# A change to a kernel

A Trainium2 kernel in raw Bass. Each change is traced through the code before it is run; then its result is given, and at the end why.

## The inputs

The reference program's inputs, by name, type and shape:

~~~text
x: float32 [8, 128, 256]
ctx_2048: float32 [8, 128, 256]
L0_attn_wq: float32 [256, 2048]
L0_attn_wk: float32 [256, 2048]
L0_attn_wv: float32 [256, 2048]
L0_attn_conv_q: float32 [4, 2048]
L0_attn_conv_k: float32 [4, 2048]
L0_attn_conv_v: float32 [4, 2048]
L0_attn_wfa: float32 [256, 128]
L0_attn_wfb: float32 [128, 16]
L0_attn_wb: float32 [256, 16]
L0_attn_wga: float32 [256, 128]
L0_attn_wgb: float32 [128, 2048]
L0_attn_a_log: float32 [16]
L0_attn_dt_bias: float32 [16]
L0_attn_o_norm_w: float32 [128]
L0_attn_wo: float32 [2048, 256]
L0_attn_ln1_w: float32 [256]
L0_attn_ln2_w: float32 [256]
L0_attn_w_gate: float32 [256, 1024]
L0_attn_w_up: float32 [256, 1024]
L0_attn_w_down: float32 [1024, 256]
L0_xattn_gamma: float32 []
L0_ffn_w_router: float32 [64, 256]
L0_ffn_w_gate: float32 [64, 256, 192]
L0_ffn_w_up: float32 [64, 256, 192]
L0_ffn_w_down: float32 [64, 192, 256]
L0_ffn_w_sh_gate: float32 [256, 192]
L0_ffn_w_sh_up: float32 [256, 192]
L0_ffn_w_sh_down: float32 [192, 256]
~~~

## The kernel

This version passes the check below. Parts that the changes do not touch are left out, as marked.

~~~python
from contextlib import ExitStack
import concourse.bass as bass
from concourse import mybir
ACT = mybir.ActivationFunctionType
ALU = mybir.AluOpType
F32 = mybir.dt.float32
BF16 = mybir.dt.bfloat16
F16 = mybir.dt.float16
U32 = mybir.dt.uint32
AX_X = mybir.AxisListType.X
P = 128
B = 8
D = 256
KD = D // P
TOK = B * P
H = 16
HALF = TOK // 2
I1 = 1024
NI = I1 // P
XH = 8
XD = P // XH
E = 64
K4 = 4
C = 32
ROW = D + E
SLOTS = E * C
I2 = 192
IH = I2 // 2
GRP = P // C
NG = E // GRP
RING = 7
XG = 4
QB = 32
NQ = P // QB
LOGQ = 5
CONST = {}
# ... lines 37 to 42 left out
NCONST = _at
HT_CONV, HT_G, HT_SB, HT = 0, 12, 12 + B, 12 + 2 * B
def constant_table(np):
# ... lines 46 to 49 left out
    def put(name, v):
        a, b = CONST[name]
        t[:, a:b] = v
# ... lines 53 to 61 left out
    put("ones", 1.0)
    put("iota", np.arange(E).reshape(NG, GRP).T.reshape(1, E))
    put("ranks", np.arange(C)[None, :])
    put("token", r + 1 + P * np.arange(B)[None, :])
# ... lines 66 to 68 left out
def need(eng, sem, count):
    if not isinstance(count, int) or count > 0:
        eng.wait_ge(sem, count)
def clear_semaphores(nc, sems):
    numbers = sorted(s.num for s in sems)
    runs, start = [], 0
    for i in range(1, len(numbers) + 1):
        if i == len(numbers) or numbers[i] != numbers[i - 1] + 1:
            runs.append(range(numbers[start], numbers[i - 1] + 1))
            start = i
    with nc.Block() as block:
        @block.sync
        def _(sp):
            for run in runs:
                sp.sem_clear(run)
class Room:
    def __init__(self, arena, start):
        self.arena, self.at = arena, start
# ... lines 87 to 100 left out
def halves(v):
    return v.rearrange("p b t -> p (b t)")
def build_prepare(nc, a, fixed, room, ps):
# ... lines 104 to 121 left out
    def const(name):
        return consts[:, CONST[name][0]:CONST[name][1]]
# ... lines 124 to 129 left out
    with ExitStack() as ctx:
        def sem(name):
            made.append(ctx.enter_context(nc.semaphore(name)))
            return made[-1]
# ... lines 134 to 141 left out
        def _(sp):
# ... lines 143 to 150 left out
            sp.dma_start(dtb, a["dt_bias"].partition_broadcast(P)).then_inc(w_in, 16)
            with nc.allow_non_contiguous_dma(reason="256 single weights, feature on partition"):
                for k in range(KD):
                    sp.dma_start(ln1[:, k:k + 1], a["ln1_w"].rearrange("(k p o) -> k p o", p=P, o=1)[k]).then_inc(w_in, 16)
            sp.dma_start(fixed["onw"], a["o_norm_w"].rearrange("(p o) -> p o", o=1)).then_inc(w_in, 16)
        W_ALL = 16 * 12
# ... lines 157 to 252 left out
def build_delta(nc, a, fixed, room, ps, wo, wo_in):
    consts, hT, lowg, heads, o_all = fixed["consts"], fixed["hT"], fixed["lowg"], fixed["heads"], fixed["o_all"]
    onw, mhalf = fixed["onw"], fixed["mhalf"]
    HB = B // 2
    SB = P // 2
    STEPS = 2
    def const(name):
        return consts[:, CONST[name][0]:CONST[name][1]]
    def half_words(*shape):
        n = 1
        for s in shape:
            n *= s
        v = room.take(n // 2).bitcast(F16)
        return v.rearrange("p (a b) -> p a b", b=shape[-1]) if len(shape) == 2 else v
# ... lines 267 to 298 left out
    def over_b(v, n):
        return v.unsqueeze(1).broadcast_to([P, B, n])
    def bank(v, n):
        return v[:, n * HB:(n + 1) * HB, :]
    def cols(v, n):
        return halves(v)[:, n * HALF:(n + 1) * HALF]
    made = []
    with ExitStack() as ctx:
        def sem(name):
            made.append(ctx.enter_context(nc.semaphore(name)))
            return made[-1]
        def sem2(name):
            return [sem(f"{name}{n}") for n in range(2)]
# ... lines 312 to 334 left out
        def all_bodies(body):
            for h in range(-1, H + 2):
                body(h, h % 2, h < H - 1, 0 <= h < H, 0 < h <= H, h > 1)
        @block.sync
        def _(sp):
            def load(dst, name, x, arrived):
                sp.dma_start(dst, a[name].rearrange("(k p) (h c) -> h p k c", p=P, c=P)[x]).then_inc(arrived, 16)
            def load_gate(x):
                sp.dma_start(wg, a["wgb"].rearrange("p (h c) -> h p c", c=P)[x]).then_inc(wg_in, 16)
            def more(x):
                return not isinstance(x, int) or x < H
# ... lines 346 to 375 left out
            def project(dst, w, n):
                for k in range(KD):
                    last = nc.tensor.matmul(cols(dst, n), w[:, k, :], hT[:, k, n * HALF:(n + 1) * HALF],
                                            start=(k == 0), stop=(k == KD - 1))
                return last
            def each(dst, lhs, rhs, some=range(B)):
                for b in some:
                    last = nc.tensor.matmul(dst[:, b, :], lhs(b), rhs(b), start=True, stop=True)
                return last
            def transposed(dst, src, some=range(B)):
                for b in some:
                    last = nc.tensor.transpose(dst[:, b, :], src(b), ident)
                return last
            def tiles(dst, lhs, rhs):
                for b in range(B):
                    for q in range(NQ):
                        s = slice(q * QB, (q + 1) * QB)
                        last = nc.tensor.matmul(dst[s, b, :], lhs[s, b, :], rhs[s, b, :], start=True, stop=True,
                                                tile_position=(q * QB, q * QB))
                return last
            def pairs(dst, dq, lhs, rhs, lq):
                for b in range(B):
                    for q in (0, 2):
                        i, o = slice((lq + q) * QB, (lq + q + 1) * QB), slice((dq + q) * QB, (dq + q + 1) * QB)
                        last = nc.tensor.matmul(dst[o, b, :], lhs[i, b, :], rhs[i, b, :], start=True, stop=True,
                                                tile_position=((lq + q) * QB, (dq + q) * QB))
                return last
# ... lines 403 to 405 left out
                def qk():
                    need(pe, gsilu_made, h - 1)
                    pe.wait_ge(qsilu_made, h + 1)
                    each(pb, lambda b: kp[:, b, :], lambda b: conv_q[:, b, :]).then_inc(qk_done, 1)
                def k_proj():
                    pe.wait_ge(wk_in, 16 * f + 16)
                    need(pe, lt_made, f)
                    project(pa, wk, 0)
                    project(pa, wk, 1).then_inc(kproj_done, 1)
                def q_proj(n):
                    if n == 0:
                        pe.wait_ge(wq_in, 16 * f + 16)
                        need(pe, pt_made, f)
                    last = project(pb, wq, n)
                    if n == 1:
                        last.then_inc(qproj_done, 1)
                def v_proj(n):
                    if n == 0:
                        pe.wait_ge(wv_in, 16 * h + 16)
                        if front:
                            pe.wait_ge(kconv_made, 3 * f + 3)
                        else:
                            pe.wait_ge(lt_made, h + 1)
                    last = project(pa, wv, n)
                    if n == 1:
                        last.then_inc(vproj_done, 1)
                def gate_proj(n):
                    if n == 0:
                        pe.wait_ge(wg_in, 16 * s + 16)
                        if front:
                            pe.wait_ge(kp_made, f + 1)
                        elif middle:
                            pe.wait_ge(pt_made, h + 1)
                        else:
                            need(pe, gsilu_made, s)
                    last = nc.tensor.matmul(cols(pb, n), wg, lowg[:, n * HALF:(n + 1) * HALF], start=True, stop=True)
                    if n == 1:
                        last.then_inc(gproj_done, 1)
                def cx(k):
                    if k == 1:
                        pe.wait_ge(ltc_made, h + 1)
                        need(pe, z6_made, h)
                    pe.wait_ge(x_made, 5 * h + k)
                    pe.nop(nofuse=True)
                    tiles(yc, ltc, xc).then_inc(cx_done, 1)
                def dz(k):
                    pe.wait_ge(yx_made, 5 * h + k)
                    pe.nop(nofuse=True)
                    tiles(dzc, yx, zc).then_inc(dz_done, 1)
                def turn_half(src, n, done):
                    for b in range(HB):
                        last = nc.tensor.transpose(turned[:, b, :], src[:, n * HB + b, :], ident)
                    last.then_inc(done, 1)
                def k_T(n):
                    if n == 0:
                        pe.wait_ge(ksilu_made, f + 1)
                        need(pe, qsum_made, 2 * f)
                    else:
                        pe.wait_ge(ksum_made, 2 * f + 1)
                    turn_half(conv_k, n, kT_done)
                def q_T(n):
                    if n == 0:
                        pe.wait_ge(qsilu_made, f + 1)
                        pe.wait_ge(ksum_made, 2 * f + 2)
                    else:
                        pe.wait_ge(qsum_made, 2 * f + 1)
                    turn_half(conv_q, n, qT_done)
                def rk_rows():
                    pe.wait_ge(rk_made, f + 1)
                    pe.wait_ge(qconv_made, 3 * f + 3)
                    transposed(pb, lambda b: rk[:, b:b + 1].broadcast_to([P, P])).then_inc(rkrep_done, 1)
                def v_T():
                    pe.wait_ge(vsilu_made, h + 1)
                    transposed(pa, lambda b: conv_v[:, b, :]).then_inc(vt_done, 1)
                def decay():
                    pe.wait_ge(gm_made, f + 1)
                    if middle:
                        pe.wait_ge(vp_made, h + 1)
                    else:
                        pe.wait_ge(kconv_made, 3 * f + 3)
                    for n in range(2):
                        last = nc.tensor.matmul(cols(pa, n), const("strict"), cols(gm, n), start=True, stop=True)
                    last.then_inc(diff_done, 1)
                def kk():
                    pe.wait_ge(kp_made, f + 1)
                    pe.wait_ge(dec_made, f + 1)
                    each(pa, lambda b: kp[:, b, :], lambda b: kp[:, b, :]).then_inc(kk_done, 1)
                def some(n):
                    return range(n * HB, (n + 1) * HB)
                def xr(n):
                    pe.wait_ge(z6_made, s + 1)
                    pe.wait_ge(v16_made, s + 1)
                    need(pe, head_made[n], s)
                    each(pd, lambda b: z7[other][:, b, :], lambda b: v16[:, b, :], some(n)).then_inc(xr_done[n], 1)
                def lu(step, n):
                    pe.wait_ge(u_made[n], 3 * s + step + 1)
                    each(pd, lambda b: lt[other][:, b, :], lambda b: u[:, b, :], some(n)).then_inc(lu_done[n], 1)
                def correct(step, n):
                    pe.wait_ge(r_made[n], 2 * s + step + 1)
                    each(pd, lambda b: z7[other][:, b, :], lambda b: r16[:, b, :], some(n)).then_inc(xr_done[n], 1)
                def outputs(n):
                    pe.wait_ge(u_made[n], 3 * s + 3)
                    each(pd, lambda b: pt[other][:, b, :], lambda b: u[:, b, :], some(n)).then_inc(o_done[n], 1)
                def o_T(n):
                    pe.wait_ge(ot_made[n], t + 1)
                    transposed(pd, lambda b: ot[:, b, :], some(n)).then_inc(ott_done[n], 1)
# ... lines 512 to 604 left out
            def squares(n, t):
                act.wait_ge(o_done[n], t + 1)
                for b in range(n * HB, (n + 1) * HB):
                    last = nc.scalar.activation(ot[:, b, :], pd[:, b, :], ACT.Square, accum_out=o_sum[:, b:b + 1])
                last.then_inc(osum_made[n], 1)
# ... lines 610 to 612 left out
                def u_copy(n):
                    act.wait_ge(xr_done[n], 3 * s + 1)
                    need(act, o_done[n], s)
                    nc.scalar.activation(bank(u, n), bank(pd, n), ACT.Copy).then_inc(u_made[n], 1)
                def squares_of(sums, done, made, freed, n):
                    act.wait_ge(done, 2 * f + n + 1)
                    if n == 0:
                        need(act, freed[0], freed[1])
                    for b in range(HB):
                        last = nc.scalar.activation(scrap[:, n * HB + b, :], turned[:, b, :], ACT.Square,
                                                    accum_out=sums[:, n * HB + b:n * HB + b + 1])
                    last.then_inc(made, 1)
                def k_squares(n):
                    squares_of(k_sum, kT_done, ksum_made, (rk_made, f), n)
                def q_squares(n):
                    squares_of(q_sum, qT_done, qsum_made, (rq_step, 4 * f), n)
# ... lines 629 to 705 left out
            def tap(conv, src, taps, tap0_made, conv_made, x, shift):
                if shift == 1:
                    dve.wait_ge(tap0_made, x + 1)
                else:
                    dve.wait_ge(conv_made, 3 * x + shift - 1)
                nc.vector.scalar_tensor_tensor(conv[:, :, shift:], src[:, :, :P - shift], taps[:, 3 - shift:4 - shift],
                                               conv[:, :, shift:], ALU.mult, ALU.add).then_inc(conv_made, 1)
# ... lines 713 to 715 left out
                def k_tap(shift):
                    tap(conv_k, pa, small[other][:, 4:8], ktap0_made, kconv_made, f, shift)
                def q_tap(shift):
                    tap(conv_q, pb, small[other][:, 0:4], qtap0_made, qconv_made, f, shift)
                def v_tap(shift):
                    tap(conv_v, pa, small[par][:, 8:12], vtap0_made, vconv_made, h, shift)
                def to_x(k):
                    dve.wait_ge(z_step, 6 * h + k + 1)
                    nc.vector.transpose(xc.rearrange("p b j -> p (b j)"), zc.rearrange("p b j -> p (b j)")).then_inc(x_made, 1)
                def level(k):
                    dve.wait_ge(cx_done, 5 * h + k)
                    nc.vector.tensor_tensor(yx, yc, over_b(const("ylevel")[:, (k - 1) * QB:k * QB], QB), ALU.mult).then_inc(yx_made, 1)
                def update(k):
                    dve.wait_ge(dz_done, 5 * h + k)
                    nc.vector.tensor_tensor(zc, zc, dzc, ALU.subtract).then_inc(z_step, 1)
                    to_x(k + 1)
                def normed(n):
                    if n == 0:
                        dve.wait_ge(ro_made, t + 1)
                    nc.vector.tensor_tensor(bank(ot, n), bank(pd, n), ro[:, n * HB:(n + 1) * HB].unsqueeze(2).broadcast_to([P, HB, P]),
                                            ALU.mult).then_inc(ot_made[n], 1)
                def head(n):
                    dve.wait_ge(ott_done[n], t + 1)
                    if n == 0:
                        dve.wait_ge(gsilu_made, t + 1)
                    nc.vector.scalar_tensor_tensor(o_all[:, t, n * HALF:(n + 1) * HALF], cols(pd, n), onw, cols(gates[par], n),
                                                   ALU.mult, ALU.mult).then_inc(head_made[n], 1)
                def residual(step, n):
                    dve.wait_ge(lu_done[n], 2 * s + step + 1)
                    dve.wait_ge(rest_made[n], 2 * s + step + 1)
                    nc.vector.tensor_tensor(bank(r16, n), bank(rest, n), bank(pd, n), ALU.subtract).then_inc(r_made[n], 1)
                def corrected(step, n):
                    dve.wait_ge(xr_done[n], 3 * s + step + 2)
                    nc.vector.tensor_tensor(bank(u, n), bank(u, n), bank(pd, n), ALU.add).then_inc(u_made[n], 1)
# ... lines 750 to 850 left out
                def leave(step, n):
                    pool.wait_ge(u_made[n], 3 * s + step + 1)
                    nc.gpsimd.tensor_tensor(bank(rest, n), bank(vp[other], n), bank(u, n), ALU.subtract).then_inc(rest_made[n], 1)
# ... lines 854 to 898 left out
                    nc.gpsimd.tensor_tensor(gm, dec, over_b(const("before"), P), ALU.mult).then_inc(strict_made, 1)
# ... lines 900 to 915 left out
def build_mlp(nc, a, fixed, room, ps, wo, wo_in):
# ... lines 917 to 931 left out
    with ExitStack() as ctx:
        def sem(name):
            return ctx.enter_context(nc.semaphore(name))
# ... lines 935 to 941 left out
        def _(sp):
            sp.dma_start(w_gate, a["w_gate"].rearrange("(k p) n -> p k n", p=P)).then_inc(w_in, 16)
            sp.dma_start(w_up, a["w_up"].rearrange("(k p) n -> p k n", p=P)).then_inc(w_in, 16)
            sp.dma_start(w_down, a["w_down"].rearrange("(c p) n -> p c n", p=P)).then_inc(w_in, 16)
            sp.dma_start(xr, a["x"].rearrange("b t d -> t b d")).then_inc(x_in, 16)
            with nc.allow_non_contiguous_dma(reason="256 single weights, feature on partition"):
                for k in range(KD):
                    sp.dma_start(ln2[:, k:k + 1], a["ln2_w"].rearrange("(k p o) -> k p o", p=P, o=1)[k]).then_inc(x_in, 16)
        def tok_cols(b):
            return ps[:, b * D:(b + 1) * D]
        def gate_ps(c):
            return ps[:, (c % 2) * 2 * TOK:(c % 2) * 2 * TOK + TOK]
        def up_ps(c):
            return ps[:, (c % 2) * 2 * TOK + TOK:(c % 2) * 2 * TOK + 2 * TOK]
# ... lines 956 to 1025 left out
        def _(pool):
            pool.wait_ge(ms_made, B)
            nc.gpsimd.tensor_scalar(tmp, ms, 1.0 / D, 1e-6, ALU.mult, ALU.add).then_inc(pool_step, 1)
            pool.wait_ge(pool_step, 1)
            nc.gpsimd.tensor_tensor(rms, tmp, fixed["mhalf"].broadcast_to([P, B]), ALU.pow).then_inc(rms_made, 1)
            pool.wait_ge(x_in, 48)
            nc.gpsimd.tensor_tensor(xr, xr, xa, ALU.add).then_inc(xr_made, 1)
def layernorm_stats(nc, dve, pool_like, x, stats, mv, done, step):
    for b in range(B):
        nc.vector.bn_stats(stats[:, b, :], x[:, b, :]).then_inc(step, 1)
    for b in range(B):
        dve.wait_ge(step, b + 1)
        nc.vector.bn_aggr(mv[:, b, :], stats[:, b, :]).then_inc(done, 1)
def gate_up_loads(sp, a, ring, g, slot, arrived):
    wgu = ring["wgu"][slot]
    for j, name in enumerate(("e_gate", "e_up")):
        sp.dma_start(wgu[:, j].rearrange("p e k n -> p e (k n)"),
                     a[name].rearrange("(g e) (p k) n -> g p e (k n)", e=GRP, k=KD)[g]).then_inc(arrived, 16)
def down_load(sp, a, ring, g, slot, arrived):
    wd = ring["wd"][slot]
    sp.dma_start(wd[0:IH].rearrange("p e c n -> p e (c n)"),
                 a["e_down"].rearrange("(g e) (p c) n -> g p e (c n)", e=GRP, c=2)[g]).then_inc(arrived, 16)
LOADS = 3 * 16
def build_cross(nc, a, fixed, room, ps, ring, ring_in):
# ... lines 1050 to 1052 left out
    NJ = XH // 2
# ... lines 1054 to 1066 left out
    def bank(i):
        return ps[:, i * HALF:(i + 1) * HALF]
# ... lines 1069 to 1071 left out
    NU = NJ * 2
    with ExitStack() as ctx:
        def sem(name):
            return ctx.enter_context(nc.semaphore(name))
# ... lines 1076 to 1081 left out
        def ctx_in(b):
            return cb_in[0] if isinstance(b, int) and b < 2 else cb_in[1]
        def sequences(eng, body):
            body(0, 0, False)
            body(1, 1, False)
            with eng.Fori(1, B // 2 - 1) as i:
                body(i * 2, 0, False)
                body(i * 2 + 1, 1, False)
            body(B - 2, 0, False)
            body(B - 1, 1, True)
        @block.sync
        def _(sp):
            sp.dma_start(gam, a["gamma"].partition_broadcast(P)).then_inc(gam_in, 16)
            rows = a["ctx"].rearrange("b p l -> p b l")
            sp.dma_start(cb[:, 0:2, :], rows[:, 0:2, :]).then_inc(cb_in[0], 16)
            sp.dma_start(cb[:, 2:B, :], rows[:, 2:B, :]).then_inc(cb_in[1], 16)
            for g in range(RING):
                gate_up_loads(sp, a, ring, g, g, ring_in[g])
                down_load(sp, a, ring, g, g, ring_in[g])
# ... lines 1101 to 1129 left out
            def scores(b, par, un):
                j, q = un // 2, un % 2
                need(pe, exp_made, NU * b + un - 1)
                nc.tensor.matmul(bank(un % 2), yb[par][:, q * P:(q + 1) * P],
                                 cm[par][:, 2 * j:2 * j + 2, :].rearrange("p o l -> p (o l)"),
                                 start=True, stop=True).then_inc(s_done, 1)
            def ctx_T(b, par):
                pe.wait_ge(ctx_in(b), 16)
                need(pe, cT_made, b)
                for l in range(2):
                    last = nc.tensor.transpose(bank(5)[:, l * P:(l + 1) * P], cb[:, b, l * P:(l + 1) * P], ident)
                last.then_inc(cT_done, 1)
            def transposes(b, un):
                pe.wait_ge(exp_made, NU * b + un + 1)
                need(pe, pT_made, NU * b + un - 1)
                for o in range(2):
                    for l in range(2):
                        last = nc.tensor.transpose(bank(2 + un % 2)[:, (2 * o + l) * P:(2 * o + l + 1) * P],
                                                   pr[un % 2][:, o, l * P:(l + 1) * P], ident)
                last.then_inc(pT_done, 1)
            def values(b, par, un):
                j, q = un // 2, un % 2
                pe.wait_ge(pT_made, NU * b + un + 1)
                if un == 0:
                    pe.wait_ge(cT_made, b + 1)
                    need(pe, ret_made, b)
                for o in range(2):
                    for l in range(2):
                        last = nc.tensor.matmul(res_ps[:, q, 2 * j + o, :], prT[un % 2][:, o, l, :], cT[par][:, l, 2 * j + o, :],
                                                start=(l == 0), stop=(l == 1))
                last.then_inc(res_done, 1)
            def result_T(b):
                pe.wait_ge(ret_made, b + 1)
                need(pe, x2_made, b)
                for q in range(2):
                    last = nc.tensor.transpose(rT_ps[:, q * P:(q + 1) * P], ret[:, q].rearrange("p h c -> p (h c)"), ident)
                last.then_inc(rT_done, 1)
            def start(b, par):
                pe.wait_ge(yb_made, b + 1)
                pe.wait_ge(cm_made, 2 * b + 2)
# ... lines 1170 to 1203 left out
            def maxima(b, un):
                dve.wait_ge(s_done, NU * b + un + 1)
                need(dve, exp_made, NU * b + un - 1)
                nc.vector.tensor_reduce(nmax[:, un % 2, :], bank(un % 2).rearrange("p (o l) -> p o l", o=2), AX_X, ALU.max,
                                        negate=True).then_inc(max_made, 1)
            def copy_T(b, un):
                dve.wait_ge(pT_done, NU * b + un + 1)
                need(dve, res_done, NU * b + un - 1)
                nc.vector.tensor_copy(prT[un % 2].rearrange("p o l q -> p (o l q)"), bank(2 + un % 2)).then_inc(pT_made, 1)
            def copy_ctx(b, par):
                dve.wait_ge(cT_done, b + 1)
                if not (isinstance(b, int) and b < 2):
                    dve.wait_ge(res_done, NU * b - NU)
                dve.wait_ge(ones_made, 2)
                nc.vector.tensor_copy(cT[par][:, :, :, 0:XD], cT_ps).then_inc(cT_made, 1)
            def divide(b):
                dve.wait_ge(res_done, NU * b + NU)
                need(dve, rT_done, b)
                nc.vector.reciprocal(rec, res_ps[:, :, :, XD:XD + 1]).then_inc(rec_made, 1)
                dve.wait_ge(rec_made, b + 1)
                nc.vector.tensor_tensor(ret, res_ps[:, :, :, 0:XD], rec.broadcast_to([P, 2, XH, XD]), ALU.mult).then_inc(ret_made, 1)
            def add(b):
                dve.wait_ge(rT_done, b + 1)
                nc.vector.scalar_tensor_tensor(x1[:, b, :], rT_ps, gam, x1[:, b, :], ALU.mult, ALU.add).then_inc(x2_made, 1)
            def body(b, par, last_one):
                started = not (isinstance(b, int) and b == 0)
                for un in range(NU):
                    copy_T(b, un)
                    if un + 2 < NU:
                        maxima(b, un + 2)
                    elif not last_one:
                        maxima(b + 1, un + 2 - NU)
                    if un == 0 and started:
                        divide(b - 1)
                    if un == 2 and started:
                        add(b - 1)
                    if un == NU // 2 and not last_one:
                        copy_ctx(b + 1, 1 - par)
            copy_ctx(0, 0)
            maxima(0, 0)
            maxima(0, 1)
            sequences(dve, body)
            divide(B - 1)
            add(B - 1)
        @block.scalar
        def _(act):
            def body(b, par):
                for un in range(NU):
                    act.wait_ge(max_made, NU * b + un + 1)
                    need(act, pT_done, NU * b + un - 1)
                    for o in range(2):
                        last = nc.scalar.activation(pr[un % 2][:, o, :], bank(un % 2)[:, o * D:(o + 1) * D], ACT.Exp,
                                                    bias=nmax[:, un % 2, o:o + 1])
                    last.then_inc(exp_made, 1)
            body(0, 0)
            body(1, 1)
            with act.Fori(1, B // 2) as i:
                body(i * 2, 0)
                body(i * 2 + 1, 1)
def build_experts(nc, a, fixed, room, ps, scratch, ring, ring_in, out):
    consts, x2, mhalf = fixed["consts"], fixed["x1"], fixed["mhalf"]
    def const(name):
        return consts[:, CONST[name][0]:CONST[name][1]]
    ident, quarter = const("ident"), const("quarter")
    idf32, idx = fixed["idf"], fixed["idx"]
    xfT, total = fixed["xfT"], fixed["acc"]
    PARTS = 3
    EH = E // 2
    xg = room.take(NG, ROW)
    early = Room(room.arena, room.at - NG * ROW)
    xf = early.take(B, D)
    oh = [early.take(B, EH).bitcast(F16) for _ in range(K4)]
    who = [early.take(B, EH).bitcast(F16) for _ in range(K4)]
    m2 = [early.take(B, EH).bitcast(F16) for _ in range(2)]
    tmp = [early.take(B, EH).bitcast(F16) for _ in range(2)]
    assert early.at <= room.at
    wr = Room(room.arena, early.at - B * EH).take(D)
    tokens = room.take(TOK // 2).bitcast(F16)
    early = Room(room.arena, room.at)
    xT = [room.take(KD, P) for _ in range(2)]
    sg = [room.take(I2) for _ in range(2)]
    gu = [room.take(I2) for _ in range(2)]
    guT = [room.take(2, P) for _ in range(2)]
    wsg, wsu = early.take(KD, I2), early.take(KD, I2)
    wfull = early.take(B, E)
    ohp = [early.take(B, C // 2).bitcast(F16) for _ in range(K4)]
    assert early.at <= room.at
    early = Room(room.arena, room.at)
    yw, yr = [room.take(D) for _ in range(2)], [room.take(D) for _ in range(2)]
    yp = [room.take(PARTS, D // 2).bitcast(BF16) for _ in range(2)]
    back = [room.take(TOK // 2).bitcast(BF16) for _ in range(2)]
    smT = early.take(2, TOK)
    wsd = early.take(2, D)
    assert early.at <= room.at
    wsel = [room.take(GRP) for _ in range(2)]
    wslot = room.take(NG)
    wrT = room.take(KD, E)
    stats, mv = room.take(B, 6), room.take(B, 2)
    r1, r2 = room.take(B), room.take(B)
    top = room.take(B, 8)
    choice = room.take(B, 8).bitcast(U32)
    cf = room.take(B, K4 // 2).bitcast(F16)
    ex = room.take(B, K4)
    sm = room.take(B, 1)
    mb = room.take(B, EH).bitcast(F16)
    pps16 = room.take(B, EH).bitcast(F16)
    ones16, before16 = room.take(P // 2).bitcast(F16), room.take(P // 2).bitcast(F16)
    iota16, ranks16 = room.take(EH).bitcast(F16), room.take(C // 2).bitcast(F16)
    pos = room.take(K4, B // 2).bitcast(F16)
    def bank(i):
        return ps[:, i * HALF:(i + 1) * HALF]
    hps = ps[:, 0:2 * TOK].rearrange("p (b k t) -> p b k t", b=B, k=KD)
    wps = bank(4)[:, 0:KD * E].rearrange("p (k e) -> p k e", k=KD)
    lps = bank(5).rearrange("p (b e) -> p b e", b=B)
    pps = bank(6).rearrange("p (b e) -> p b e", b=B)
    tps = bank(7)[:, 0:NG]
    acc = ps[:, 4 * HALF:8 * HALF].rearrange("p (b d) -> p b d", b=B)
    def two_banks(i):
        return ps[:, i * HALF:(i + 2) * HALF]
    sh_gate_ps, sh_up_ps = [two_banks(0), two_banks(4)], [two_banks(2), two_banks(0)]
    with ExitStack() as ctx:
        def sem(name):
            return ctx.enter_context(nc.semaphore(name))
        wr_in, ws_in, tokens_in, rows_out = sem("wr_in"), sem("ws_in"), sem("tokens_in"), sem("rows_out")
        stat_step, stat_made, r_step, xf_made = sem("rstat_step"), sem("rstat_made"), sem("rr_step"), sem("xf_made")
        wrT_done, wrT_made, xfT_done, xfT_made, lg_done = sem("wrT_done"), sem("wrT_made"), sem("xfT_done"), sem("xfT_made"), sem("lg_done")
        cvt, step, ex_in, ex_made = sem("f16_made"), sem("route_step"), sem("ex_in"), sem("rexp_made")
        wexp_in, wexp_made, wfull_made = sem("wexp_in"), sem("wexp_made"), sem("wfull_made")
        oh_made, m_made, pos_done, pps_made = sem("one_hot_made"), sem("choice_made"), sem("pos_done"), sem("pps_made")
        who_made, ohp_made, table_done, idx_made = sem("who_made"), sem("ohp_made"), sem("table_done"), sem("idx_made")
        sh_gate_done, sh_up_done, sh_sg_made, sh_m_made = sem("sh_gate_done"), sem("sh_up_done"), sem("sh_sg_made"), sem("sh_m_made")
        xg_in = [sem(f"xg_in{i}") for i in range(NG)]
        xT_done, xT_made, gu_done, sg_made, gu_made = sem("xT_done"), sem("xT_made"), sem("gu_done"), sem("esg_made"), sem("gu_made")
        guT_done, guT_made, y_done = sem("guT_done"), sem("guT_made"), sem("y_done")
        wsel_made, w_made, yw_made, y1_made, yr_made, y2_made, y3_made = (
            sem("wsel_made"), sem("w_made"), sem("yw_made"), sem("y1_made"), sem("yr_made"), sem("y2_made"), sem("y3_made"))
        back_made, acc_done, total_made, out_done = sem("back_made"), sem("acc_done"), sem("total_made"), sem("out_done")
        block = ctx.enter_context(nc.Block())
        rows = scratch["rows"][1:TOK + 1].rearrange("(b t) c -> t b c", t=P)
        @block.sync
        def _(sp):
            sp.dma_start(wr[0:E], a["w_router"]).then_inc(wr_in, 16)
            for dst, name in ((wsg, "sh_gate"), (wsu, "sh_up")):
                sp.dma_start(dst, a[name].rearrange("(k p) n -> p k n", p=P)).then_inc(ws_in, 16)
            sp.dma_start(wsd[0:IH], a["sh_down"].rearrange("(c p) n -> p c n", p=IH)).then_inc(ws_in, 16)
            sp.dma_start(scratch["rows"][0:1], a["empty"]).then_inc(rows_out, 16)
            sp.dma_start(tokens, a["tokens"].partition_broadcast(P)).then_inc(tokens_in, 16)
            sp.wait_ge(xf_made, B)
            sp.dma_start(rows[:, :, 0:D], xf).then_inc(rows_out, 16)
            sp.wait_ge(wfull_made, 1)
            with nc.allow_non_contiguous_dma(reason="64 weights per token"):
                sp.dma_start(rows[:, :, D:ROW], wfull).then_inc(rows_out, 16)
            for g in range(RING, NG):
                slot = g % RING
                sp.wait_ge(gu_done, g - RING + 1)
                gate_up_loads(sp, a, ring, g, slot, ring_in[slot])
                sp.wait_ge(y_done, g - RING + 1)
                down_load(sp, a, ring, g, slot, ring_in[slot])
        @block.tensor
        def _(pe):
            def shared(c, w, dst, some, done):
                for n in some:
                    for k in range(KD):
                        last = nc.tensor.matmul(dst[0:IH, n * HALF:(n + 1) * HALF], w[:, k, c * IH:(c + 1) * IH],
                                                xfT[:, k, n * HALF:(n + 1) * HALF], start=(k == 0), stop=(k == KD - 1))
                if 1 in some:
                    last.then_inc(done, 1)
            pe.wait_ge(wr_in, 16)
            for k in range(KD):
                last = nc.tensor.transpose(wps[:, k, :], wr[0:E, k * P:(k + 1) * P], ident[0:E, 0:E])
            last.then_inc(wrT_done, 1)
            for b in range(B):
                pe.wait_ge(xf_made, b + 1)
                for k in range(KD):
                    last = nc.tensor.transpose(hps[:, b, k, :], xf[:, b, k * P:(k + 1) * P], ident)
                if b % 2:
                    last.then_inc(xfT_done, 1)
            pe.wait_ge(wrT_made, 1)
            for b in range(B):
                if b % 2 == 0:
                    pe.wait_ge(xfT_made, b // 2 + 1)
                for k in range(KD):
                    last = nc.tensor.matmul(lps[:, b, :], xfT[:, k, b * P:(b + 1) * P], wrT[:, k, :],
                                            start=(k == 0), stop=(k == KD - 1))
            last.then_inc(lg_done, 1)
            pe.wait_ge(ws_in, 48)
            shared(0, wsg, sh_gate_ps[0], (0, 1), sh_gate_done)
            shared(0, wsu, sh_up_ps[0], (0, 1), sh_up_done)
            pe.wait_ge(m_made, 1)
            pe.wait_ge(cvt, 2)
            for b in range(B):
                for b2 in range(b + 1):
                    last = nc.tensor.matmul(pps[:, b, :], before16 if b2 == b else ones16, mb[:, b2, :],
                                            start=(b2 == 0), stop=(b2 == b))
            last.then_inc(pos_done, 1)
            pe.wait_ge(wexp_in, 1)
            shared(1, wsg, sh_gate_ps[1], (0, 1), sh_gate_done)
            pe.wait_ge(sh_sg_made, 1)
            shared(1, wsu, sh_up_ps[1], (0, 1), sh_up_done)
            pe.wait_ge(who_made, K4)
            for j in range(K4):
                pe.wait_ge(ohp_made, j + 1)
                for b in range(B):
                    for q in range(GRP):
                        last = nc.tensor.matmul(tps[q * C:(q + 1) * C], ohp[j][:, b, :],
                                                who[j].rearrange("p b (q g) -> p b q g", q=GRP)[:, b, q, :],
                                                start=(j == 0 and b == 0), stop=(j == K4 - 1 and b == B - 1), tile_position=(0, q * C))
            last.then_inc(table_done, 1)
            pe.wait_ge(sh_m_made, 2)
            pe.wait_ge(idx_made, 2)
            for b in range(B):
                for c in range(2):
                    nc.tensor.matmul(acc[:, b, :], smT[0:IH, c, b * P:(b + 1) * P], wsd[0:IH, c, :],
                                     start=(c == 0 and b % 2 == 0), stop=False)
            def tokens_T(g):
                pe.wait_ge(xg_in[g], 16)
                need(pe, xT_made, g)
                for k in range(KD):
                    last = nc.tensor.transpose(bank(0)[:, k * P:(k + 1) * P],
                                               xg[:, g, 0:D].rearrange("p (c k) -> p k c", k=KD)[:, k, :], ident)
                last.then_inc(xT_done, 1)
            def gate_up(g):
                s = g % RING
                pe.wait_ge(xT_made, g + 1)
                pe.wait_ge(ring_in[s], LOADS * turn(g, RING))
                need(pe, gu_made, g)
                for e in range(GRP):
                    for k in range(KD):
                        last = nc.tensor.matmul(bank(1)[e * C:(e + 1) * C, 0:2 * I2].rearrange("p (j n) -> p j n", j=2),
                                                xT[g % 2][:, k, e * C:(e + 1) * C], ring["wgu"][s][:, :, e, k, :],
                                                start=(k == 0), stop=(k == KD - 1))
                last.then_inc(gu_done, 1)
            def hidden_T(g):
                pe.wait_ge(gu_made, g + 1)
                need(pe, guT_made, g)
                for c in range(2):
                    last = nc.tensor.transpose(bank(2)[0:IH, c * P:(c + 1) * P],
                                               gu[g % 2].rearrange("p (i c) -> p c i", c=2)[:, c, :], ident)
                last.then_inc(guT_done, 1)
            def down(g):
                s = g % RING
                pe.wait_ge(guT_made, g + 1)
                need(pe, yw_made, g)
                need(pe, y1_made, g)
                for e in range(GRP):
                    for c in range(2):
                        last = nc.tensor.matmul(bank(3)[e * C:(e + 1) * C, 0:D], guT[g % 2][0:IH, c, e * C:(e + 1) * C],
                                                ring["wd"][s][0:IH, e, c, :], start=(c == 0), stop=(c == 1))
                last.then_inc(y_done, 1)
            def combine(g, some):
                if some[0] == 0:
                    pe.wait_ge(back_made, g + 1)
                    pe.wait_ge(y3_made, g + 1)
                for b in some:
                    for p in range(PARTS):
                        last = nc.tensor.matmul(acc[:, b, :], back[g % 2][:, b * P:(b + 1) * P], yp[g % 2][:, p, :],
                                                start=False, stop=(g == NG - 1 and p == PARTS - 1 and b % 2 == 1))
                    if g == NG - 1 and b % 2:
                        last.then_inc(acc_done, 1)
                if g < NG - 1 and some[-1] == B - 1:
                    last.then_inc(acc_done, 1)
            tokens_T(0)
            gate_up(0)
            for g in range(NG):
                if g + 1 < NG:
                    tokens_T(g + 1)
                hidden_T(g)
                if g + 1 < NG:
                    gate_up(g + 1)
                if g:
                    combine(g - 1, (0, 1, 2, 3))
                down(g)
                if g:
                    combine(g - 1, (4, 5, 6, 7))
            combine(NG - 1, tuple(range(B)))
        @block.scalar
        def _(act):
            nc.scalar.activation(ones16, const("ones"), ACT.Copy).then_inc(cvt, 1)
            nc.scalar.activation(before16, const("before"), ACT.Copy).then_inc(cvt, 1)
            nc.scalar.activation(iota16, const("iota"), ACT.Copy).then_inc(cvt, 1)
            nc.scalar.activation(ranks16, const("ranks"), ACT.Copy).then_inc(cvt, 1)
            act.wait_ge(wrT_done, 1)
            nc.scalar.activation(wrT, wps, ACT.Copy).then_inc(wrT_made, 1)
            for i in range(B // 2):
                act.wait_ge(xfT_done, i + 1)
                nc.scalar.activation(xfT[:, :, 2 * i * P:2 * (i + 1) * P].rearrange("p k (b t) -> p b k t", b=2),
                                     hps[:, 2 * i:2 * i + 2], ACT.Copy).then_inc(xfT_made, 1)
            act.wait_ge(wexp_in, 1)
            nc.scalar.activation(wfull, wfull, ACT.Exp).then_inc(wexp_made, 1)
            act.wait_ge(ex_in, 1)
            nc.scalar.activation(ex, ex, ACT.Exp).then_inc(ex_made, 1)
            act.wait_ge(sh_gate_done, 1)
            nc.scalar.activation(smT[0:IH, 0, :], sh_gate_ps[0][0:IH], ACT.Silu).then_inc(sh_sg_made, 1)
            act.wait_ge(pos_done, 1)
            nc.scalar.activation(pps16, pps, ACT.Copy).then_inc(pps_made, 1)
            act.wait_ge(sh_gate_done, 2)
            nc.scalar.activation(smT[0:IH, 1, :], sh_gate_ps[1][0:IH], ACT.Silu).then_inc(sh_sg_made, 1)
            def gate(g):
                act.wait_ge(gu_done, g + 1)
                need(act, gu_made, g - 1)
                nc.scalar.activation(sg[g % 2], bank(1)[:, 0:I2], ACT.Silu).then_inc(sg_made, 1)
            gate(0)
            for g in range(NG):
                if g + 1 < NG:
                    gate(g + 1)
                act.wait_ge(y_done, g + 1)
                act.wait_ge(w_made, g + 1)
                need(act, y3_made, g - 1)
                nc.scalar.activation(yw[g % 2], bank(3)[:, 0:D], ACT.Copy, scale=wslot[:, g:g + 1]).then_inc(yw_made, 1)
                need(act, acc_done, g - 1)
                nc.scalar.activation(yp[g % 2][:, 0, :], bank(3)[:, 0:D], ACT.Copy, scale=wslot[:, g:g + 1]).then_inc(y1_made, 1)
                act.wait_ge(yr_made, g + 1)
                nc.scalar.activation(yp[g % 2][:, 1, :], yr[g % 2], ACT.Copy).then_inc(y2_made, 1)
            for b in range(0, B, 2):
                act.wait_ge(total_made, b // 2 + 1)
                act.dma_start(out.rearrange("b t d -> t b d")[:, b:b + 2, :], total[:, b:b + 2, :]).then_inc(out_done, 16)
            act.wait_ge(out_done, 16 * (B // 2))
        @block.vector
        def _(dve):
            n = [0]
            def then(ins):
                n[0] += 1
                ins.then_inc(step, 1)
                dve.wait_ge(step, n[0])
            layernorm_stats(nc, dve, None, x2, stats, mv, stat_made, stat_step)
            dve.wait_ge(r_step, 2)
            for b in range(B):
                nc.vector.tensor_scalar(xf[:, b, :], x2[:, b, :], mv[:, b, 0:1], r2[:, b:b + 1],
                                        ALU.subtract, ALU.mult).then_inc(xf_made, 1)
            dve.wait_ge(lg_done, 1)
            for b in range(B):
                last = nc.vector.max(top[:, b, :], lps[:, b, :])
            then(last)
            nc.vector.tensor_tensor(ex, top[:, :, 0:K4], top[:, :, 0:1].broadcast_to([P, B, K4]), ALU.subtract).then_inc(ex_in, 1)
            for b in range(B):
                last = nc.vector.max_index(choice[:, b, :], top[:, b, :], lps[:, b, :])
            then(last)
            then(nc.vector.tensor_copy(cf, choice[:, :, 0:K4]))
            nc.vector.tensor_tensor(wfull, lps, top[:, :, 0:1].broadcast_to([P, B, E]), ALU.subtract).then_inc(wexp_in, 1)
            dve.wait_ge(cvt, 4)
            for j in range(K4):
                nc.vector.tensor_tensor(oh[j], iota16.unsqueeze(1).broadcast_to([P, B, E]),
                                        cf[:, :, j:j + 1].broadcast_to([P, B, E]), ALU.is_equal).then_inc(oh_made, 1)
            dve.wait_ge(oh_made, 2)
            nc.vector.tensor_tensor(m2[0], oh[0], oh[1], ALU.add)
            dve.wait_ge(oh_made, 4)
            then(nc.vector.tensor_tensor(m2[1], oh[2], oh[3], ALU.add))
            nc.vector.tensor_tensor(mb, m2[0], m2[1], ALU.add).then_inc(m_made, 1)
            dve.wait_ge(ex_made, 1)
            then(nc.vector.tensor_reduce(sm.rearrange("p b o -> p (b o)"), ex, AX_X, ALU.add))
            then(nc.vector.reciprocal(sm, sm))
            dve.wait_ge(wexp_made, 1)
            nc.vector.tensor_tensor(wfull, wfull, sm.broadcast_to([P, B, E]), ALU.mult).then_inc(wfull_made, 1)
            for j in range(K4):
                nc.vector.tensor_tensor(who[j], oh[j], const("token").unsqueeze(2).broadcast_to([P, B, E]), ALU.mult).then_inc(who_made, 1)
            dve.wait_ge(pps_made, 1)
            for j in range(K4):
                then(nc.vector.tensor_tensor(tmp[j % 2], oh[j], pps16, ALU.mult))
                with nc.allow_low_precision("whole numbers up to 1024"):
                    then(nc.vector.tensor_reduce(pos[:, j, :], tmp[j % 2], AX_X, ALU.add))
                nc.vector.tensor_tensor(ohp[j], ranks16.unsqueeze(1).broadcast_to([P, B, C]),
                                        pos[:, j, :].unsqueeze(2).broadcast_to([P, B, C]), ALU.is_equal).then_inc(ohp_made, 1)
            def sh_product(c):
                dve.wait_ge(sh_sg_made, c + 1)
                dve.wait_ge(sh_up_done, c + 1)
                nc.vector.tensor_tensor(smT[0:IH, c, :], smT[0:IH, c, :], sh_up_ps[c][0:IH], ALU.mult).then_inc(sh_m_made, 1)
            sh_product(0)
            dve.wait_ge(table_done, 1)
            nc.vector.tensor_copy(idx, tps).then_inc(idx_made, 1)
            nc.vector.tensor_copy(idf32, tps).then_inc(idx_made, 1)
            sh_product(1)
            def token_copy(g):
                dve.wait_ge(xT_done, g + 1)
                need(dve, gu_done, g - 1)
                nc.vector.tensor_copy(xT[g % 2].rearrange("p k c -> p (k c)"), bank(0)[:, 0:D]).then_inc(xT_made, 1)
            def weights(g):
                nc.vector.tensor_tensor(wsel[g % 2], xg[:, g, D + GRP * g:D + GRP * (g + 1)], quarter, ALU.mult).then_inc(wsel_made, 1)
                dve.wait_ge(wsel_made, g + 1)
                nc.vector.tensor_reduce(wslot[:, g:g + 1], wsel[g % 2], AX_X, ALU.add).then_inc(w_made, 1)
            def hidden(g):
                dve.wait_ge(sg_made, g + 1)
                need(dve, guT_done, g - 1)
                nc.vector.tensor_tensor(gu[g % 2], sg[g % 2], bank(1)[:, I2:2 * I2], ALU.mult).then_inc(gu_made, 1)
            token_copy(0)
            weights(0)
            hidden(0)
            dve.wait_ge(tokens_in, 16)
            for g in range(NG):
                if g + 1 < NG:
                    token_copy(g + 1)
                    weights(g + 1)
                dve.wait_ge(guT_done, g + 1)
                need(dve, y_done, g - 1)
                nc.vector.tensor_copy(guT[g % 2][0:IH].rearrange("p c n -> p (c n)"), bank(2)[0:IH, 0:2 * P]).then_inc(guT_made, 1)
                need(dve, acc_done, g - 1)
                nc.vector.tensor_scalar(back[g % 2], tokens, idf32[:, g:g + 1], None, ALU.is_equal).then_inc(back_made, 1)
                if g + 1 < NG:
                    hidden(g + 1)
                dve.wait_ge(yw_made, g + 1)
                dve.wait_ge(y1_made, g + 1)
                need(dve, y2_made, g - 1)
                nc.vector.tensor_tensor(yr[g % 2], yw[g % 2], yp[g % 2][:, 0, :], ALU.subtract).then_inc(yr_made, 1)
                dve.wait_ge(y2_made, g + 1)
                nc.vector.tensor_tensor(yp[g % 2][:, 2, :], yr[g % 2], yp[g % 2][:, 1, :], ALU.subtract).then_inc(y3_made, 1)
            for i in range(B // 2):
                dve.wait_ge(acc_done, NG + i)
                nc.vector.tensor_tensor(total[:, 2 * i:2 * i + 2, :], x2[:, 2 * i:2 * i + 2, :], acc[:, 2 * i:2 * i + 2, :],
                                        ALU.add).then_inc(total_made, 1)
        @block.gpsimd
        def _(pool):
            pool.wait_ge(stat_made, B)
            nc.gpsimd.tensor_scalar(r1, mv[:, :, 1], 1e-5, None, ALU.add).then_inc(r_step, 1)
            pool.wait_ge(r_step, 1)
            nc.gpsimd.tensor_tensor(r2, r1, mhalf.broadcast_to([P, B]), ALU.pow).then_inc(r_step, 1)
            pool.wait_ge(idx_made, 2)
            pool.wait_ge(rows_out, 48)
            for g in range(NG):
                nc.gpsimd.indirect_dma_start(xg[:, g, :], None, scratch["rows"], bass.IndirectOffsetOnAxis(idx[:, g:g + 1], 0),
                                             bounds_check=TOK, oob_is_err=True).then_inc(xg_in[g], 16)
def turn(g, n):
    return g // n + 1
NAMES = {
    "x": "x", "ctx": "ctx_2048", "wq": "L0_attn_wq", "wk": "L0_attn_wk", "wv": "L0_attn_wv", "conv_q": "L0_attn_conv_q",
    "conv_k": "L0_attn_conv_k", "conv_v": "L0_attn_conv_v", "wfa": "L0_attn_wfa", "wfb": "L0_attn_wfb", "wb": "L0_attn_wb",
    "wga": "L0_attn_wga", "wgb": "L0_attn_wgb", "a_log": "L0_attn_a_log", "dt_bias": "L0_attn_dt_bias",
    "o_norm_w": "L0_attn_o_norm_w", "wo": "L0_attn_wo", "ln1_w": "L0_attn_ln1_w", "ln2_w": "L0_attn_ln2_w",
    "w_gate": "L0_attn_w_gate", "w_up": "L0_attn_w_up", "w_down": "L0_attn_w_down", "gamma": "L0_xattn_gamma",
    "w_router": "L0_ffn_w_router", "e_gate": "L0_ffn_w_gate", "e_up": "L0_ffn_w_up", "e_down": "L0_ffn_w_down",
    "sh_gate": "L0_ffn_w_sh_gate", "sh_up": "L0_ffn_w_sh_up", "sh_down": "L0_ffn_w_sh_down",
}
ARENA = 53200
def decoder_kernel(nc, a, out, scratch):
    with ExitStack() as ctx:
        arena = ctx.enter_context(nc.sbuf_tensor("arena", [P, ARENA], F32))
        psum = ctx.enter_context(nc.psum_tensor("psum", [P, 8 * HALF], F32))
        wo_in = ctx.enter_context(nc.semaphore("wo_in"))
        ring_in = [ctx.enter_context(nc.semaphore(f"ring_in{i}")) for i in range(RING)]
        ps = psum[:, :]
        base = Room(arena, 0)
        fixed = {"consts": base.take(NCONST), "mhalf": base.take(1), "onw": base.take(1), "x0": base.take(B, D)}
        low = base.at
        fixed["hT"] = base.take(KD, TOK)
        fixed["lowg"] = base.take(TOK)
        fixed["heads"] = base.take(H, HT)
        after_prepare = base.at
        prep = Room(arena, after_prepare)
        clear_semaphores(nc, build_prepare(nc, a, fixed, prep, ps))
        fixed["o_all"] = base.take(H, TOK)
        split = (KD + 1) * TOK // D
        wo = [Room(arena, low).take(split, D), Room(arena, ARENA - (H - split) * D).take(H - split, D)]
        clear_semaphores(nc, build_delta(nc, a, fixed, base, ps, wo, wo_in))
        assert base.at <= ARENA - (H - split) * D
        fixed["x1"] = Room(arena, low).take(B, D)
        build_mlp(nc, a, fixed, Room(arena, after_prepare + H * TOK), ps, wo, wo_in)
        rest = Room(arena, low + B * D)
        ring = {"wgu": [], "wd": []}
        for _ in range(RING):
            ring["wgu"].append(rest.take(2, GRP, KD, I2))
            ring["wd"].append(rest.take(GRP, 2, D))
        fixed["idf"] = rest.take(NG)
        fixed["idx"] = rest.take(NG).bitcast(U32)
        fixed["xfT"] = Room(arena, low - B * D).take(KD, TOK)
        fixed["acc"] = Room(arena, low - B * D).take(B, D)
        fixed["ctx"] = Room(arena, low - B * D).take(B, D)
        build_cross(nc, a, fixed, Room(arena, rest.at), ps, ring, ring_in)
        build_experts(nc, a, fixed, Room(arena, rest.at), ps, scratch, ring, ring_in, out)
def kernel(**inputs):
    import numpy as np
    import concourse.bacc as bacc
    from concourse.bass_utils import run_bass_kernel_spmd
    nc = bacc.Bacc("TRN2", target_bir_lowering=False, num_devices=1)
    arrays, a = {}, {}
    for name, full in NAMES.items():
        v = np.ascontiguousarray(inputs[full])
        if v.ndim == 0:
            v = v.reshape(1)
        arrays["in_" + name] = v
    arrays["in_consts"] = constant_table(np)
    arrays["in_tokens"] = np.arange(1, TOK + 1).astype(np.float16)
    arrays["in_empty"] = np.zeros((1, ROW), np.float32)
    for key, v in arrays.items():
        a[key[3:]] = nc.dram_tensor(key, v.shape, mybir.dt.from_np(v.dtype), kind="ExternalInput").ap()
    out = nc.dram_tensor("out", (B, P, D), F32, kind="ExternalOutput").ap()
    scratch = {"rows": nc.dram_tensor("rows", (TOK + 1, ROW), F32, kind="Internal").ap()}
    decoder_kernel(nc, a, out, scratch)
    got = run_bass_kernel_spmd(nc, [arrays], core_ids=[0])
    return got.results[0]["out"]
~~~

## The check

Each version is built for the chip and then run in the instruction-level simulator with its race detector on. The run must end, and the outputs must be finite and agree with the reference within bounds. A version can fail by a data race, a semaphore race, a deadlock, NaN or inf, wrong values, a read of memory that it has not written, or a refusal by the build. The simulator fills memory that was never written with NaN and refuses most reads of bytes that still belong to an earlier tile. The race detector takes semaphore waits and drains, with what follows from them, as order. Queue order serves between TensorE's matmuls and transposes, except in the row-tile case below; on another engine it does not order a compute instruction's write after an earlier compute instruction's read, whatever the distance. It also counts as data races, when nothing orders them, two engines on one PSUM bank and 32-partition quadrant, reads included; two matmuls from different row tiles of one tiling mode into one bank and quadrant; and two Pool instructions in which different Q7 cores both read or both write the same 16 partitions, the cores being counted from each operand's start partition. A wait on an engine's compute instruction covers its earlier compute instructions. Most reads of SBUF or PSUM bytes last written under another tensor's name are refused, padding included.

## Change 1, to the kernel above

~~~diff
--- before.py
+++ after.py
@@ -1409,10 +1409,9 @@
                                                 who[j].rearrange("p b (q g) -> p b q g", q=GRP)[:, b, q, :],
                                                 start=(j == 0 and b == 0), stop=(j == K4 - 1 and b == B - 1), tile_position=(0, q * C))
             last.then_inc(table_done, 1)
-            pe.wait_ge(sh_m_made, 2)
-            pe.wait_ge(idx_made, 2)
-            for b in range(B):
-                for c in range(2):
+            def shared_down(c):
+                pe.wait_ge(sh_m_made, c + 1)
+                for b in range(B):
                     nc.tensor.matmul(acc[:, b, :], smT[0:IH, c, b * P:(b + 1) * P], wsd[0:IH, c, :],
                                      start=(c == 0 and b % 2 == 0), stop=False)
             def tokens_T(g):
@@ -1462,16 +1461,21 @@
                         last.then_inc(acc_done, 1)
                 if g < NG - 1 and some[-1] == B - 1:
                     last.then_inc(acc_done, 1)
+            pe.wait_ge(idx_made, 2)
+            shared_down(0)
+            pe.wait_ge(sh_m_made, 2)
             tokens_T(0)
             gate_up(0)
+            tokens_T(1)
+            shared_down(1)
             for g in range(NG):
-                if g + 1 < NG:
-                    tokens_T(g + 1)
                 hidden_T(g)
                 if g + 1 < NG:
                     gate_up(g + 1)
                 if g:
                     combine(g - 1, (0, 1, 2, 3))
+                if g + 2 < NG:
+                    tokens_T(g + 2)
                 down(g)
                 if g:
                     combine(g - 1, (4, 5, 6, 7))
@@ -1587,11 +1591,10 @@
             token_copy(0)
             weights(0)
             hidden(0)
+            token_copy(1)
+            weights(1)
             dve.wait_ge(tokens_in, 16)
             for g in range(NG):
-                if g + 1 < NG:
-                    token_copy(g + 1)
-                    weights(g + 1)
                 dve.wait_ge(guT_done, g + 1)
                 need(dve, y_done, g - 1)
                 nc.vector.tensor_copy(guT[g % 2][0:IH].rearrange("p c n -> p (c n)"), bank(2)[0:IH, 0:2 * P]).then_inc(guT_made, 1)
@@ -1599,6 +1602,9 @@
                 nc.vector.tensor_scalar(back[g % 2], tokens, idf32[:, g:g + 1], None, ALU.is_equal).then_inc(back_made, 1)
                 if g + 1 < NG:
                     hidden(g + 1)
+                if g + 2 < NG:
+                    token_copy(g + 2)
+                    weights(g + 2)
                 dve.wait_ge(yw_made, g + 1)
                 dve.wait_ge(y1_made, g + 1)
                 need(dve, y2_made, g - 1)
~~~

### Trace

1. Hunks in order.
   - PE: the shared-expert down block becomes `shared_down(c)`, waiting `sh_m_made` >= c + 1. It touches `acc` (banks 4 to 7), `smT` and `wsd`.
   - PE main sequence: `idx_made` 2, `shared_down(0)`, `sh_m_made` 2, `tokens_T(0)`, `gate_up(0)`, `tokens_T(1)`, `shared_down(1)`. In the loop, `tokens_T(g + 2)` sits before `down(g)`. Bank 0, `xT_done`.
   - DVE prologue: `token_copy(1)` and `weights(1)` after `hidden(0)`.
   - DVE loop: `token_copy(g + 2)` and `weights(g + 2)` after `hidden(g + 1)`. `xT`, `wsel`, `wslot`.

2. Accumulation flags of the split. HALF is 512 words, so one bank holds two values of b. In `shared_down(0)`, b=0 has `start=(c == 0 and b % 2 == 0)` true and clears bank 4's bits. b=1 has start false, finds its columns' bits clear and overwrites. `shared_down(1)` has start false everywhere and adds. No later start touches banks 4 to 7, because the tokens and gate work uses banks 0 to 3. The sums are therefore the same as with c innermost, which agrees with the Trainium skill's PSUM page on `first_mm`.

3. Who else uses banks 4 to 7 just before `shared_down(0)`?
   - Bank 7 (`tps`) is read by the two DVE copies that raise `idx_made`; the wait for 2 covers both.
   - Bank 6 (`pps`) is read by the ACT copy that raises `pps_made`. DVE waits for that before making `ohp`, PE waits on `ohp_made`, so this is covered.
   - Bank 5 as `lps` is read by DVE up to the subtraction that raises `wexp_in`, and PE waited for `wexp_in`.
   - Banks 4 and 5 are also `sh_gate_ps[1]`, by `[two_banks(0), two_banks(4)]`. That use needs its own step.

4. Does anything finish the read of `sh_gate_ps[1]` before PE writes bank 4? The reader is ACT:
   `act.wait_ge(sh_gate_done, 2)` then `nc.scalar.activation(smT[0:IH, 1, :], sh_gate_ps[1][0:IH], ACT.Silu).then_inc(sh_sg_made, 1)`.
   It reads partitions 0 to 95 of banks 4 and 5 and raises `sh_sg_made` to 2. Only a chain through that value, or through a later ACT instruction, can order PE after it.

   PE's waits after it issues `shared(1, wsg, ...)` are these:
   - `pe.wait_ge(sh_sg_made, 1)`: met by the first Silu.
   - `who_made` 4: DVE work that needs `oh` and the token constants, not the second Silu.
   - `ohp_made` 1 to 4: DVE work after `pps_made` 1, and on ACT that copy stands before the second Silu.
   - `idx_made` 2: DVE copies after `table_done`. Before them DVE ran `sh_product(0)`, which waits `sh_sg_made` 1 and `sh_up_done` 1.
   - `sh_m_made` 1: the result of `sh_product(0)` alone.

   The wait that would carry `sh_sg_made` 2 is in `sh_product(1)`, which DVE issues after both `idx` copies and which raises `sh_m_made` to 2. Before the change PE waited for 2 ahead of any `acc` write. Now `pe.wait_ge(sh_m_made, 2)` stands after `shared_down(0)`.

   With numbers: `sh_m_made` = 1, `idx_made` = 2 and `sh_sg_made` = 1 is a permitted state. PE may then issue its first matmul, b=0, c=0, start true, writing bank 4 on all 128 partitions, while ACT has not finished, or even begun, its read of banks 4 and 5. The matmuls for b=0 to 3 all hit those two banks. The suspicion stands: an unordered PE write against an ACT read of the same bytes, in quadrants 0 to 2 of banks 4 and 5. The Trainium skill's PSUM page describes two engines on one bank and quadrant as a `PSUM_COLLISION`, and overwritten gate values would also reach `smT`.

5. Could elapsed time close it? The one-hot and table work on DVE and PE is long, so ACT will usually have finished. The check takes semaphore waits and drains as order, and neither exists here, so the pair stays unordered whatever the durations.

6. The other uses of `sh_m_made` and bank 0: `tokens_T(0)` writes bank 0, which `sh_product(1)` reads as `sh_up_ps[1]`. The wait for `sh_m_made` 2 stands directly before it. That one is closed, as is `shared_down(1)` reading `smT[0:IH, 1, :]`.

7. Do later writers overrun `smT` and `wsd` now that `shared_down(1)` is later? `early` lays them (2048 + 512 words) over `yw`, `yr`, `yp` and `back`. The first such write is `back[0]` or `yw[0]`. DVE reaches `back` only after `guT_done` 1, from `hidden_T(0)`, issued on PE after `shared_down(1)`. ACT reaches `yw` after `y_done` 1, later still. A wait on a PE compute instruction covers the earlier compute ones.

8. Deadlock, first trips. PE `tokens_T(1)` needs `xT_made` 1, from `token_copy(0)`. DVE `hidden(0)` needs `sg_made` 1, from `gate(0)` after `gu_done` 1. DVE `token_copy(1)` needs `xT_done` 2, which PE raised without needing anything newer.
   - Trip 0: PE `gate_up(1)` needs `xT_made` 2 and `gu_made` 1; `tokens_T(2)` needs `xT_made` 2. DVE `token_copy(2)` needs `xT_done` 3 and `gu_done` 1. `down(0)` follows on PE, then DVE waits `yw_made` 1.
   - Middle trip g=5: `combine(4, ...)` needs `y3_made` 5 and `back_made` 5, from DVE trip 4; `tokens_T(7)` needs `xT_made` 7, from `token_copy(6)` in DVE trip 4.
   - Last trips: NG is 16, so g=13 transposes group 15, and g=14 and 15 skip.
   No cycle appears.

9. Reuse in the earlier DVE work. `token_copy(2)` overwrites `xT[0]`, guarded by `gu_done` 1. `weights(2)` overwrites `wsel[0]`, read by the reduction of `weights(0)`; the wait for `wsel_made` 2 inside `weights(1)` is on a later DVE instruction and covers that reduction. `xg[:, g]` has landed, since `xT_done` g + 1 follows PE's wait on `xg_in[g]`.

10. Weighing. One fault was found: `shared_down(0)` writes banks 4 and 5 unordered against the second shared-expert Silu. The missing order exists on every schedule under the detector's rule, while the loop shift, the flags, the aliases and the counts close. The forecast is a failure by a data race in PSUM, reported before the routed loop starts.

Verdict before the run: it fails with a data race (chance of passing: 4 in 100).

### Result

The version failed with a data race.

~~~text
PsumBankConflict: PSUM bank conflict (core 0): PE WRITE(psum) and the earlier Activation READ(psum) both use PSUM bank 4, partitions 0-31, and nothing orders them: the earlier instruction is Activation instruction #938 and engine PE is only synchronized with Activation instructions through #937.
Prior Instruction I-15749 : ACT Activation wait:S[sh_gate_done]>=2 out=[dt.float32@arena_set+49494:[[53200, 96], [1, 1024]]] in=[dt.float32@psum_set+2048:[[4096, 96], [1, 1024]], 0, 1, 0] func=ActivationFunctionType.Silu  update:S[sh_sg_made]++1
Current Instruction I-14815 :  PE Matmult wait:S[sh_m_made]>=1 out=[dt.float32@psum_set+2048:[[4096, 128], [1, 256]]] in=[dt.float32@arena_set+50518:[[53200, 96], [1, 256]], dt.float32@arena_set+48470:[[53200, 96], [1, 128]]] start_tensor_calc=True stop_tensor_calc=False tile_size=(128, 128) tile_position=(0, 0) 
~~~

## Trying a fix

Step 4 found this fault. Activation instruction #938 is the second shared-expert Silu, reading `sh_gate_ps[1]`; the PE write is the first matmul of `shared_down(0)` into bank 4. PE is ordered only through #937. The second increment of `sh_sg_made` supplies the missing order.

~~~diff
--- before.py
+++ after.py
@@ -1463,4 +1463,5 @@
                     last.then_inc(acc_done, 1)
             pe.wait_ge(idx_made, 2)
+            pe.wait_ge(sh_sg_made, 2)
             shared_down(0)
             pe.wait_ge(sh_m_made, 2)
~~~

`sh_sg_made` reaches 2 only when the Silu that reads banks 4 and 5 completes, so every `acc` write now follows that read. The Silu needs only `sh_gate_done` 2, raised earlier on PE, so no cycle arises. `shared_down(0)` still avoids waiting for `sh_product(1)`. A fault hidden in the shifted routed loop is the remaining risk; its counts for `xT_made`, `xT_done`, `gu_done` and `wsel_made` close on recounting. Chance of passing: 93 in 100.

The patched version passed the check.

The run confirms that the wait cures the fault and that the shifted loop passes the simulator; the patched version was not run on a chip. It gives up only the overlap of `shared_down(0)` with the second Silu. That was unsafe for b=0 to 3, in banks 4 and 5; b=4 to 7 write banks 6 and 7, which this Silu does not touch, but they stand behind b=0 to 3 in PE's queue. The forecast's "needs only `sh_gate_done` 2" is false: ACT's queue first passes other waits, `act.wait_ge(pos_done, 1)` among them, though PE needs nothing from after the new wait to satisfy them.

## Why change 1 failed

The deciding rule is that two engines on one PSUM bank and quadrant need an order between them; it stands in the check's rules and on the Trainium skill's PSUM page. Before the change, `pe.wait_ge(sh_m_made, 2)` stood ahead of every `acc` write and carried the second Silu's completion through `sh_product(1)`.

On a chip no semaphore prevents the overlap, which that page says raises `PSUM_COLLISION` and mostly corrupts the reader; a write that came early would also replace the gate values. How often this happens is not run.

The trace in hindsight. The forecast of the failure was right. Step 4 decided it, by listing PE's waits after `shared(1, wsg, ...)` and following each one back to ACT. Its first matmul, b=0 and c=0, is the one that the message reports. Step 5's "ACT will usually have finished" is a timing guess, not run, and nothing rested on it. The patched version keeps the split, the loop shift and the later `shared_down(1)`, so the simulator accepts together what steps 2 and 6 to 9 closed.

To carry over. When a wait for a count of 2 is split so that part of the work starts at 1, list every other buffer whose last reader the second count covered, PSUM banks reused under another name included, and find what still orders the early part after that reader.
